# A change to a kernel

A Trainium2 kernel in raw Bass. Each change is traced through the code before it is run; then its result is given, and at the end why.

## The inputs

From the reference program:

~~~python
kernel_name = 'mk_lm_tower_d1_tok_ids512_r4_312ec1'
~~~

The reference program's inputs, by name, type and shape:

~~~text
x: int32 [128, 128]
L0_tok_pos_table: float32 [512, 128]
L0_tok_nest_table: float32 [16, 128]
L0_tok_seg_table: float32 [8, 128]
L0_tok_W: float32 [384, 128]
L0_attn_wq: float32 [128, 8, 64]
L0_attn_bq: float32 [8, 64]
L0_attn_wk: float32 [128, 8, 64]
L0_attn_bk: float32 [8, 64]
L0_attn_wv: float32 [128, 8, 64]
L0_attn_bv: float32 [8, 64]
L0_attn_wo: float32 [8, 64, 128]
L0_attn_bo: float32 [128]
L0_ffn_router_w: float32 [8, 128]
L0_ffn_router_b: float32 [8]
L0_ffn_fc1_w: float32 [8, 512, 128]
L0_ffn_fc1_b: float32 [8, 512]
L0_ffn_fc2_w: float32 [8, 128, 256]
L0_ffn_fc2_b: float32 [8, 128]
~~~

## The kernel

This version passes the check below. Parts that the changes do not touch are left out, as marked.

~~~python
import numpy as np
import concourse.bass as bass
from concourse import mybir
from concourse.alu_op_type import AluOpType as ALU
from contextlib import ExitStack
S = 128
D = 128
HEADS, HD = 8, 64
PAIRS = HEADS // 2
NEST, SEG = 16, 8
PARTS = 3
CODES = PARTS * (NEST + SEG)
EXPERTS, HID = 8, 256
FC1 = 2 * HID
GB = 4
OB = 2 * GB
NEG_INF = -10000000000.0
HUGE = 3.0e38
EPS = 1e-5
# ... lines 20 to 27 stand in the diff
    for k in range(OB):
        half, n = k // GB, k % GB
# ... lines 30 to 35 stand in the diff
        steps.append(("value", half + 1, n))
        late("mix", k - 1)
        steps.append(("exp", k, 0))
        steps.append(("key", half + 1, n))
        if n == 0:
            late("route_ranks", g - 1)
        elif n == 1:
            late("route_norm", g)
            steps.append(("onehot", half + 2))
        elif n == 2:
            late("route_normT", g)
        elif n == 3:
            late("route_logits", g)
        late("mixT", k - 1)
        steps.append(("exp", k, 1))
        if n == 0:
            late("route_rows", g - 1)
            late("scatter", g - 1, 0)
        elif n == 1:
            steps.append(("embed", half + 2))
            steps.append(("residual", half + 1))
            late("route_weight", g - 1)
            late("route_scale", g)
        elif n == 2:
            steps.append(("norm", half + 2))
            late("scatter", g - 1, 1)
# ... lines 62 to 71 stand in the diff
def build(nc, a, out, hmid, codes_dram, xs, ys, spare, nseq):
    F32, F32R, BF16, I32 = mybir.dt.float32, mybir.dt.float32r, mybir.dt.bfloat16, mybir.dt.int32
# ... lines 74 to 76 left out
    octets = nseq // OB
    chunks = 4 if nseq == 128 else 2
    per_chunk = octets // chunks
# ... lines 80 to 85 stand in the diff
            return ctx.enter_context(nc.sbuf_tensor(name, shape, dt))
        def sem(name):
            return ctx.enter_context(nc.semaphore(name))
        led = []
        def led_sem(name):
            s = sem(name)
            led.append(s)
            return s
        ident = sb("ident", [128, 128])
# ... lines 95 to 115 left out
        xT_hi = [sb(f"xT_hi{i}", [D, GB * S], F32R) for i in range(2)]
        xT_lo = [sb(f"xT_lo{i}", [D, GB * S], F32R) for i in range(2)]
# ... lines 118 to 121 left out
        def scratch(room, parts, cols, dt=F32):
            at = taken[room]
# ... lines 124 to 137 left out
        masked = [sb(f"masked{i}", [S, HEADS, S]) for i in range(2)]
        neg_max = [sb(f"neg_max{i}", [S, HEADS]) for i in range(2)]
        probs = [sb(f"probs{i}", [S, HEADS, S]) for i in range(2)]
        sums = [sb(f"sums{i}", [S, HEADS]) for i in range(2)]
        inv_sums = sb("inv_sums", [S, HEADS])
        probsT = sb("probsT", [S, HEADS, S])
# ... lines 144 to 147 left out
        earlier = sb("earlier", [128, 128], BF16)
        ones = sb("ones", [128, 128], BF16)
# ... lines 150 to 163 left out
        rows_all = sb("rows_all", [S, 2, per_chunk * OB], I32)
        weights_all = sb("weights_all", [S, 2, per_chunk * OB])
        ends = sb("ends", [1, EXPERTS], I32)
        tile_no = sb("tile_no", [1, TILES]); tiles_f = sb("tiles_f", [1, EXPERTS]); tiles_i = sb("tiles_i", [1, EXPERTS], I32)
        tiles_end = sb("tiles_end", [1, EXPERTS]); passed = masked[0][0:1].rearrange("p a b -> p (a b)")[:, 0:TILES * EXPERTS].rearrange("p (t e) -> p t e", e=EXPERTS)
        tab = sb("tab", [1, 4, TILES]); tile_row = sb("tile_row", [1, TILES], I32); tile_expert = sb("tile_expert", [1, TILES], I32)
        zeros = sb("zeros", [S, D])
        w1_hi = sb("w1_hi", [D, EXPERTS * FC1], F32R); w1_lo = sb("w1_lo", [D, EXPERTS * FC1], F32R)
        w1_raw = [kT[1], qT[1]]
# ... lines 173 to 185 stand in the diff
        s_codes_out = sem("s_codes_out"); s_pool = sem("s_pool"); s_dve = sem("s_dve"); s_table_ps = sem("s_table_ps")
        s_table = sem("s_table"); s_whi = sem("s_whi"); s_wlo = sem("s_wlo"); s_out = sem("s_out")
        codes_in = [led_sem("codes_in0"), led_sem("codes_in1")]
        onehot_ready = led_sem("onehot_ready"); embed_full = led_sem("embed_full"); embedded = led_sem("embedded")
        moments_ready = led_sem("moments_ready"); normed_ready = led_sem("normed_ready"); normT_full = led_sem("normT_full")
        xhi_ready = led_sem("xhi_ready"); xlo_ready = led_sem("xlo_ready")
        qk_full = led_sem("qk_full"); qk_ready = led_sem("qk_ready"); v_full = led_sem("v_full"); v_ready = led_sem("v_ready")
        scores_full = led_sem("scores_full"); masked_ready = led_sem("masked_ready"); max_ready = led_sem("max_ready")
        probs_ready = led_sem("probs_ready"); pTa_full = led_sem("pTa_full"); pTb_full = led_sem("pTb_full")
        pTa_ready = led_sem("pTa_ready"); pTb_ready = led_sem("pTb_ready"); mix_full = led_sem("mix_full")
        mixed_ready = led_sem("mixed_ready"); mixT_full = led_sem("mixT_full"); mixT_ready = led_sem("mixT_ready")
        project_full = led_sem("project_full"); h2_ready = led_sem("h2_ready")
        h2_stored = [led_sem("h2_stored0"), led_sem("h2_stored1")]
        var_ready = led_sem("var_ready"); var2_ready = led_sem("var2_ready"); rstd_ready = led_sem("rstd_ready"); rstd2_ready = led_sem("rstd2_ready")
        bn_done = led_sem("bn_done"); inv_ready = led_sem("inv_ready"); h2_part = led_sem("h2_part")
        p_own = sem("p_own")
        residual_ready = led_sem("residual_ready")
        bn2_done = led_sem("bn2_done"); moments2_ready = led_sem("moments2_ready"); normed2_ready = led_sem("normed2_ready")
        x2T_full = led_sem("x2T_full"); x2T_ready = led_sem("x2T_ready"); logits_full = led_sem("logits_full")
        logits_ready = led_sem("logits_ready"); top_ready = led_sem("top_ready"); top_at_ready = led_sem("top_at_ready")
        top_no_ready = led_sem("top_no_ready"); gap_ready = led_sem("gap_ready"); chosen_ready = led_sem("chosen_ready")
        picked_ready = led_sem("picked_ready"); gap_exp_ready = led_sem("gap_exp_ready")
        gap_one_ready = led_sem("gap_one_ready"); weight0_ready = led_sem("weight0_ready"); weight1_ready = led_sem("weight1_ready")
        weights_kept = led_sem("weights_kept"); ranks_full = led_sem("ranks_full"); ranks_ready = led_sem("ranks_ready")
        filled_step = led_sem("filled_step"); rows_a = led_sem("rows_a"); rows_b = led_sem("rows_b"); rows_c = led_sem("rows_c")
        row_ready = led_sem("row_ready"); rows_kept = led_sem("rows_kept"); filled_next = led_sem("filled_next")
# ... lines 212 to 242 stand in the diff
                sp.sem_inc(s, LEAD)
            sp.dma_start(x_raw[:], a["x"]).then_inc(s_x, 16)
# ... lines 245 to 264 left out
            for n in range(EXPERTS):
                sp.dma_start(xs[EXPERTS * R + n * S:EXPERTS * R + (n + 1) * S], zeros[:]).then_inc(s_trash, 16)
            sp.wait_ge(s_trash, 16 * EXPERTS)
            sp.wait_ge(s_bparts, 1)
            for n in range(PARTS):
                sp.dma_start(b1_parts[n:n + 1].rearrange("p (e n) -> p e n", e=EXPERTS), b_parts[n * EXPERTS:(n + 1) * EXPERTS, 0:FC1]).then_inc(s_bmoved, 16)
                sp.dma_start(b2_parts[n:n + 1].rearrange("p (e n) -> p e n", e=EXPERTS), b_parts[n * EXPERTS:(n + 1) * EXPERTS, FC1:]).then_inc(s_bmoved, 16)
# ... lines 272 to 274 left out
            sp.dma_start(cd[nseq:nseq + OB], codes_sb[0:OB]).then_inc(s_codes_out, 16)
            sp.wait_ge(s_codes_out, 32)
            def load_codes(G, par):
# ... lines 278 to 285 stand in the diff
                        load_codes(2 * o + 3, 1)
                    if st[0] == "route_norm":
                        G = 2 * o + st[1]
                        sp.wait_ge(h2_ready, LEAD + GB * (G + 1))
                        sp.dma_start(hview[G], h2[st[1] % 2][:]).then_inc(h2_stored[st[1] % 2], 16)
            def pad(c):
                sp.wait_ge(ends_ready, LEAD + c + 1)
                carry_wait(sp)
                for e in range(EXPERTS):
                    end = sp.value_load(ends[0:1, e:e + 1], min_val=0, max_val=EXPERTS * R - S)
                    sp.dma_start(xs[bass.ds(end, S)], zeros[:]).then_inc(padded, 16)
# ... lines 297 to 344 stand in the diff
            def link(ins):
                own[0] += 1
# ... lines 347 to 368 left out
            def step(o, st):
# ... lines 370 to 408 left out
                elif kind == "route_rows":
                    G, par = 2 * o + i, i % 2
                    pool.wait_ge(row_ready, LEAD + G + 1)
                    carry_wait(pool)
                    pool.tensor_copy(rows_all[:, :, bass.ds(place(o, i), GB)], row[par][:]).then_inc(rows_kept, 1)
                elif kind == "scatter":
                    par, k = i % 2, st[2]
                    for j in range(GB):
                        pool.indirect_dma_start(xs, bass.IndirectOffsetOnAxis(ap=row[par][:, k, j:j + 1].bitcast(U32), axis=0),
                                                normed2[par][:, j], None).then_inc(scattered[par], 16)
                elif kind == "route_weight":
                    G = 2 * o + i
                    pool.wait_ge(weight1_ready, LEAD + G + 1)
                    carry_wait(pool)
                    pool.tensor_copy(weights_all[:, :, bass.ds(place(o, i), GB)], weight[:]).then_inc(weights_kept, 1)
# ... lines 424 to 473 stand in the diff
            for n in range(EXPERTS):
                act.dma_start(ys[n * R:(n + 1) * R].rearrange("(p r) d -> p r d", p=S),
                              zeros[:].unsqueeze(1).broadcast_to([S, R // S, D])).then_inc(s_yzero, 16)
            act.dma_start(ys[EXPERTS * R:].rearrange("(p r) d -> p r d", p=S),
# ... lines 478 to 480 left out
            nc.scalar.copy(w_hi[:], w_raw[:]).then_inc(s_whi, 1)
            act.wait_ge(s_whi, 2)
            act.wait_ge(s_w1, 16 * 5)
            for n in range(2):
# ... lines 485 to 509 stand in the diff
                    G, par = 2 * o + i, i % 2
                    act.wait_ge(normT_full, LEAD + G + 1)
                    act.wait_ge(v_full, LEAD + GB * (G - 1))
                    act.wait_ge(qk_full, LEAD + 2 * PAIRS * (G - 1))
                    nc.scalar.copy(xT_hi[par][:], ps[:, ROT]).then_inc(xhi_ready, 1)
                elif kind in ("query", "key"):
                    G, par, pair = 2 * o + i, i % 2, st[2]
                    n = 2 * pair + (kind == "key")
                    act.wait_ge(qk_full, LEAD + 2 * PAIRS * G + n + 1)
                    if n == 0:
                        act.wait_ge(scores_full, LEAD + GB * (G - 1))
                    if kind == "query":
                        nc.scalar.activation(qT[par][:, pair], ps[:, QK], ACT.Identity, bias=bias_q8[:, pair:pair + 1],
                                             scale=HD ** -0.5).then_inc(qk_ready, 1)
                    else:
                        nc.scalar.activation(kT[par][:, pair], ps[:, QK], ACT.Identity, bias=bias_qk[:, 1, pair:pair + 1],
                                             scale=1.0).then_inc(qk_ready, 1)
                elif kind == "exp":
                    b, par, half = OB * o + i, i % 2, st[2]
                    if half == 0:
# ... lines 530 to 535 stand in the diff
                    if half == 1:
                        ins.then_inc(probs_ready, 1)
                elif kind == "probsT":
                    b = OB * o + i
                    act.wait_ge(pTa_full, LEAD + b + 1)
                    act.wait_ge(mix_full, LEAD + b)
                    nc.scalar.copy(probsT[:, 0:4], ps[:, PROBST]).then_inc(pTa_ready, 1)
                elif kind == "route_ranks":
                    G = 2 * o + i
                    act.wait_ge(gap_ready, LEAD + G + 1)
                    act.wait_ge(weight1_ready, LEAD + G)
                    nc.scalar.activation(gap_exp[:], gap[:], ACT.Exp).then_inc(gap_exp_ready, 1)
                elif kind == "mixT":
                    b = OB * o + i
                    act.wait_ge(mixT_full, LEAD + b + 1)
                    act.wait_ge(project_full, LEAD + b)
# ... lines 552 to 567 stand in the diff
            def link(ins):
                own[0] += 1
# ... lines 570 to 617 left out
            for n in range(2):
                dve.wait_ge(s_w1hi, n + 1)
                cols = slice(n * EXPERTS * FC1 // 2, (n + 1) * EXPERTS * FC1 // 2)
# ... lines 621 to 638 left out
            def step(o, st):
# ... lines 640 to 782 left out
            def table(c):
# ... lines 784 to 799 left out
                link(V.tensor_reduce(tab[:, 1], passed[:], AX, ALU.add))
                link(V.tensor_tensor(tab[:, 1], tile_no[:], tab[:, 1], ALU.subtract))
                link(V.tensor_scalar(tab[:, 1], tab[:, 1], float(S), None, ALU.mult))
                link(V.scalar_tensor_tensor(tab[:, 1], tab[:, 0], float(R), tab[:, 1], ALU.mult, ALU.add))
# ... lines 804 to 851 stand in the diff
            pe.wait_ge(s_w, 16 * 4)
            T.matmul(ps[:, ROT, 0:D], posT[:], w_emb[:, 0], start=True, stop=True, skip_group_check=True)
            T.matmul(ps[0:CODES, ROT, D:2 * D], nestT[:], w_emb[:, 1], start=False, stop=False, skip_group_check=True)
            T.matmul(ps[0:CODES, ROT, D:2 * D], segT[:], w_emb[:, 2], start=False, stop=True, skip_group_check=True).then_inc(s_table_ps, 1)
# ... lines 856 to 863 left out
            def step(o, st, last_rot):
# ... lines 865 to 895 left out
                elif kind in ("query", "key"):
                    pair = st[2]
# ... lines 898 to 902 left out
                    cols = slice(pair * 128, (pair + 1) * 128)
                    three(ps[:, QK], w_hi[:, w, cols], w_lo[:, w, cols], xT_hi[par][:], xT_lo[par][:]).then_inc(qk_full, 1)
                elif kind == "value":
# ... lines 906 to 909 left out
                    cols = slice(j * S, (j + 1) * S)
                    three(ps[:, ROT], xT_hi[par][:, cols], xT_lo[par][:, cols], w_hi[:, 2], w_lo[:, 2]).then_inc(v_full, 1)
                elif kind == "scores":
# ... lines 913 to 916 left out
                    cols = slice(j * S, (j + 1) * S)
                    for pair in range(PAIRS):
                        for e in range(2):
                            rows = slice(e * HD, (e + 1) * HD)
# ... lines 921 to 969 left out
                elif kind == "route_ranks":
                    wait_rot()
                    pe.wait_ge(picked_ready, LEAD + G + 1)
                    n = GB * EXPERTS
# ... lines 974 to 1018 stand in the diff
                for st in steps:
                    step(o, st, before)
                    if st[0] in ROT_STEPS:
# ... lines 1022 to 1037 stand in the diff
    nc = bacc.Bacc("TRN2", target_bir_lowering=False, num_devices=1)
    i = {k: np.asarray(v) for k, v in i.items()}
    nseq = i["x"].shape[0]
    nest, seg = i["L0_tok_nest_table"].T, i["L0_tok_seg_table"].T
# ... lines 1042 to 1057 left out
    a = {k: nc.dram_tensor("in_" + k, v.shape, mybir.dt.from_np(v.dtype), kind="ExternalInput").ap() for k, v in laid.items()}
    out = nc.dram_tensor("out_h", (nseq, S, D), mybir.dt.float32, kind="ExternalOutput").ap()
# ... lines 1060 to 1066 stand in the diff
    r = run(nc, [{"in_" + k: v for k, v in laid.items()}], core_ids=[0])
    return r.results[0]["out_h"]
~~~

## The check

Each version is built for the chip and then run in the instruction-level simulator with its race detector on. The run must end, and the outputs must be finite and agree with the reference within bounds. A version can fail by a data race, a semaphore race, a deadlock, NaN or inf, wrong values, a read of memory that it has not written, or a refusal by the build. The simulator fills memory that was never written with NaN and refuses most reads of bytes that still belong to an earlier tile.

## Change 1, to the kernel above

~~~diff
--- before.py
+++ after.py
@@ -20,8 +20,11 @@
 TABLE_STEPS = 13
 SW_LEAD = 16
 LEAD = 64
-def octet_steps(previous):
+def octet_steps(previous, combine):
     steps = []
+    def combining(*step):
+        if combine:
+            steps.append(step)
     def late(*step):
         if step[1] >= 0 or previous:
             steps.append(step)
@@ -30,6 +33,15 @@
         g = half - 1
         steps.append(("scores", k))
         late("project", k - 2)
+        if k == 0:
+            combining("total_load", 0)
+            combining("total_load", 1)
+            combining("total_rows", 0)
+        if k == 5:
+            combining("total_store", 0)
+        combining("gather", k)
+        if k > 0:
+            combining("total", k - 1)
         steps.append(("query", half + 1, n))
         steps.append(("max", k))
         late("probsT", k - 1)
@@ -62,10 +74,14 @@
         elif n == 3:
             steps.append(("normT", half + 2))
             late("route_choose", g)
+    combining("total", OB - 1)
+    combining("total_store", 1)
     return steps
+def combine_steps():
+    return [st for st in octet_steps(False, True) if st not in octet_steps(False, False)]
 def last_steps():
     return [(st[0], st[1] + (OB if st[0] in ("project", "probsT", "mix", "mixT") else 2), *st[2:])
-            for st in octet_steps(True) if st[1] < 0]
+            for st in octet_steps(True, False) if st[1] < 0]
 def first_steps():
     return ([(w, g) for g in range(2) for w in ("onehot", "embed", "norm", "normT")] + [("residual", 0)] +
             [(w, 0, n) for n in range(PAIRS) for w in ("query", "value", "key")])
@@ -80,6 +96,7 @@
     U32 = mybir.dt.uint32
     R = per_chunk * OB * S + S
     TILES = 2 * per_chunk * OB + EXPERTS
+    QUADS = TILES // 4
     ctx = ExitStack()
     with ctx:
         def sb(name, shape, dt=F32):
@@ -173,13 +190,15 @@
         w2 = sb("w2", [128, EXPERTS * 2 * D])
         b_mask = sb("b_mask", [PARTS * EXPERTS, PARTS])
         b1_parts = sb("b1_parts", [PARTS, EXPERTS * FC1], BF16); b2_parts = sb("b2_parts", [PARTS, EXPERTS * D], BF16)
-        xt = [sb(f"xt{i}", [S, D]) for i in range(4)]
-        x3_hi = [sb(f"x3_hi{i}", [D, S], F32R) for i in range(2)]; x3_lo = [sb(f"x3_lo{i}", [D, S], F32R) for i in range(2)]
-        gate = [sb(f"gate{i}", [S, HID]) for i in range(2)]; act_out = [sb(f"act_out{i}", [S, HID]) for i in range(2)]
-        actT = [sb(f"actT{i}", [128, 2, S]) for i in range(2)]
-        y = [sb(f"y{i}", [S, D]) for i in range(4)]
+        gate = [sb(f"gate{i}", [S, HID]) for i in range(2)]
+        xt = [probs[0][:, i * GB:(i + 1) * GB] for i in range(2)]
+        y = [probs[1][:, i * GB:(i + 1) * GB] for i in range(2)]
+        x3_hi = [xT_hi[0], sb("x3_hi", [D, GB * S], F32R)]; x3_lo = [xT_lo[0], sb("x3_lo", [D, GB * S], F32R)]
+        act_out = [masked[1][:, 2 * i:2 * i + 2].rearrange("p a s -> p (a s)") for i in range(4)]
+        actT = [probsT[:, 2 * i:2 * i + 2] for i in range(4)]
         rows_now = sb("rows_now", [S, 2, OB], I32); weights_now = sb("weights_now", [S, 2, OB])
-        y_rows = sb("y_rows", [S, 2, OB, D]); h_back = sb("h_back", [S, OB, D])
+        y_rows = [sb(f"y_rows{i}", [S, 2, D]) for i in range(4)]
+        total = [sb(f"total{i}", [S, GB, D]) for i in range(2)]
         ps = ctx.enter_context(nc.psum_tensor("ps", [128, 8, 512], F32))
         SCORES, PROBST, MIX, MIXT, QK, ROT = 0, 2, 4, 5, 6, 7
         s_const = sem("s_const"); s_x = sem("s_x"); s_w = sem("s_w"); s_wqkv = sem("s_wqkv"); s_codes = sem("s_codes")
@@ -212,31 +231,32 @@
         scattered = [sem("scattered0"), sem("scattered1")]
         filled_start = led_sem("filled_start"); ends_ready = led_sem("ends_ready"); padded = led_sem("padded")
         table_own = led_sem("table_own"); table_ready = led_sem("table_ready")
-        xt_in = [led_sem(f"xt_in{i}") for i in range(4)]
+        xt_in = [led_sem(f"xt_in{i}") for i in range(2)]
         x3T_full = led_sem("x3T_full"); x3hi_ready = led_sem("x3hi_ready"); x3lo_ready = led_sem("x3lo_ready")
         fc1_full = led_sem("fc1_full"); gate_ready = led_sem("gate_ready"); act_ready = led_sem("act_ready")
         actT_full = led_sem("actT_full"); actT_ready = led_sem("actT_ready"); fc2_full = led_sem("fc2_full")
-        y_ready = led_sem("y_ready"); y_stored = [led_sem(f"y_stored{i}") for i in range(4)]
+        y_ready = led_sem("y_ready"); y_stored = [led_sem(f"y_stored{i}") for i in range(2)]
         rows_now_ready = led_sem("rows_now_ready"); weights_now_ready = led_sem("weights_now_ready")
-        y_in = sem("y_in"); h_in = led_sem("h_in"); half_total = led_sem("half_total"); total_ready = led_sem("total_ready")
-        out_stored = led_sem("out_stored")
+        y_in = [sem(f"y_in{i}") for i in range(4)]
+        h_in = [led_sem("h_in0"), led_sem("h_in1")]; half_total = led_sem("half_total"); total_ready = led_sem("total_ready")
+        out_stored = [led_sem("out_stored0"), led_sem("out_stored1")]
         s_w1 = sem("s_w1"); s_w1hi = sem("s_w1hi"); s_w1lo = sem("s_w1lo"); s_bias = sem("s_bias"); s_bparts = sem("s_bparts")
         s_bmoved = sem("s_bmoved"); s_zero = sem("s_zero"); s_yzero = sem("s_yzero"); wait_carried = sem("wait_carried"); s_trash = sem("s_trash"); s_pool2 = sem("s_pool2")
         block = ctx.enter_context(nc.Block())
         hview = hmid.rearrange("(g j) s d -> g s j d", j=GB)
         def carry_wait(eng):
             eng.sem_inc(wait_carried, 1)
-        XB, HB, AB, YB = 0, 2, 4, 6
-        def each_tile(eng, c, tile, kinds, lags):
-            def at(q, m):
-                tile(c, q, m, [x for x, lag in zip(kinds, lags) if 0 <= 4 * q + m - lag < TILES])
-            for m in range(4):
-                at(0, m)
-            with eng.Fori(1, TILES // 4) as q:
-                for m in range(4):
-                    tile(c, q, m, kinds)
-            for m in range(max(lags)):
-                at(TILES // 4, m)
+        XB, HB, AB, YB = 0, 1, 5, 7
+        def each_quad(eng, c, quad):
+            with eng.Fori(0, QUADS // 2 - 1) as pair:
+                quad(c, pair, 0)
+                quad(c, pair, 1)
+            quad(c, QUADS // 2 - 1, 0)
+            quad(c, QUADS // 2 - 1, 1, last=True)
+        def each_chunk(eng, chunk):
+            chunk(0, False)
+            with eng.Fori(1, chunks) as c:
+                chunk(c, True)
         @block.sync
         def _(sp):
             for s in led:
@@ -278,8 +298,10 @@
                 sp.wait_ge(onehot_ready, LEAD + G - 1)
                 sp.dma_start(code_rows[par][0:PARTS * NEST], codes_dram[0:1, bass.ds(G * GB * S, GB * S)].broadcast_to([PARTS * NEST, GB * S])).then_inc(codes_in[par], 16)
                 sp.dma_start(code_rows[par][PARTS * NEST:CODES], codes_dram[1:2, bass.ds(G * GB * S, GB * S)].broadcast_to([PARTS * SEG, GB * S])).then_inc(codes_in[par], 16)
-            def octet(o, steps):
+            def octet(o, c, steps):
                 for st in steps:
+                    if st[0] in ("total_load", "total_store"):
+                        combine(o - per_chunk, c - 1, st)
                     if st == ("scores", 0):
                         load_codes(2 * o + 2, 0)
                     if st == ("scores", 4):
@@ -297,48 +319,55 @@
                 sp.wait_ge(padded, LEAD + 16 * EXPERTS * (c + 1))
                 for par in range(2):
                     sp.wait_ge(scattered[par], SW_LEAD + 16 * 2 * GB * per_chunk * (c + 1))
+                for slot in range(4):
+                    sp.wait_ge(y_in[slot], SW_LEAD + 64 * per_chunk * c)
                 sp.wait_ge(table_ready, LEAD + 2 * (c + 1))
-            def tile(c, q, m, load=True, store=True):
-                i = 4 * q
-                n = c * TILES + i + m
-                if load:
-                    sp.wait_ge(x3T_full, LEAD + n - 3)
-                    carry_wait(sp)
-                    first = sp.value_load(tile_row[0:1, bass.ds(i + m, 1)], min_val=0, max_val=EXPERTS * R + EXPERTS * S - S)
-                    sp.dma_start(xt[m][:], xs[bass.ds(first, S)]).then_inc(xt_in[m], 16)
-                if store:
-                    sp.wait_ge(y_ready, LEAD + n - 3)
-                    carry_wait(sp)
-                    first = sp.value_load(tile_row[0:1, bass.ds(i + m - 4, 1)], min_val=0, max_val=EXPERTS * R + EXPERTS * S - S)
-                    sp.dma_start(ys[bass.ds(first, S)], y[m][:]).then_inc(y_stored[m], 16)
-            def combine(o):
-                sp.wait_ge(out_stored, LEAD + 16 * o)
-                sp.dma_start(h_back[:], hmid.rearrange("(o j) s d -> o s j d", j=OB)[o]).then_inc(h_in, 16)
-                sp.wait_ge(total_ready, LEAD + 2 * (o + 1))
-                sp.dma_start(out.rearrange("(o j) s d -> o s j d", j=OB)[o], h_back[:]).then_inc(out_stored, 16)
+            def row_of(c, tile):
+                return sp.value_load(tile_row[0:1, bass.ds(tile, 1)], min_val=0, max_val=EXPERTS * R + EXPERTS * S - S)
+            def load_quad(c, pair, z):
+                sp.wait_ge(x3T_full, LEAD + c * QUADS + 2 * pair + z - 1)
+                carry_wait(sp)
+                for j in range(4):
+                    first = row_of(c, 8 * pair + 4 * z + j)
+                    sp.dma_start(xt[z][:, j], xs[bass.ds(first, S)]).then_inc(xt_in[z], 16)
+            def quad(c, pair, z, last=False):
+                if not (isinstance(pair, int) and pair == QUADS // 2 - 1):
+                    load_quad(c, pair + 1, z)
+                sp.wait_ge(y_ready, LEAD + c * QUADS + 2 * pair + z + 1)
+                carry_wait(sp)
+                for j in range(4):
+                    first = row_of(c, 8 * pair + 4 * z + j)
+                    sp.dma_start(ys[bass.ds(first, S)], y[z][:, j]).then_inc(y_stored[z], 16)
+            def combine(o, c, st):
+                half = st[1]
+                if st[0] == "total_load":
+                    sp.wait_ge(out_stored[half], LEAD + 16 * o)
+                    for par in range(2):
+                        sp.wait_ge(h2_stored[par], LEAD + 16 * per_chunk * (c + 1))
+                    sp.dma_start(total[half][:], hmid.rearrange("(o h j) s d -> o h s j d", h=2, j=GB)[o, half]).then_inc(h_in[half], 16)
+                else:
+                    sp.wait_ge(total_ready, LEAD + OB * o + GB * (half + 1))
+                    sp.dma_start(out.rearrange("(o h j) s d -> o h s j d", h=2, j=GB)[o, half], total[half][:]).then_inc(out_stored[half], 16)
             load_codes(0, 0)
             load_codes(1, 1)
             sp.wait_ge(s_yzero, 16 * (EXPERTS + 1))
-            with sp.Fori(0, chunks) as c:
-                octet(c * per_chunk, octet_steps(False))
+            def chunk(c, before):
+                octet(c * per_chunk, c, octet_steps(False, before))
                 if per_chunk > 1:
                     with sp.Fori(1, per_chunk) as i:
-                        octet(c * per_chunk + i, octet_steps(True))
-                octet(c * per_chunk + per_chunk - 1, last_steps())
+                        octet(c * per_chunk + i, c, octet_steps(True, before))
+                octet(c * per_chunk + per_chunk - 1, c, last_steps())
                 pad(c)
-                for m in range(4):
-                    tile(c, 0, m, store=False)
-                with sp.Fori(1, TILES // 4) as q:
-                    for m in range(4):
-                        tile(c, q, m)
-                for m in range(4):
-                    tile(c, TILES // 4, m, load=False)
-                for par in range(2):
-                    sp.wait_ge(h2_stored[par], LEAD + 16 * per_chunk * (c + 1))
-                carry_wait(sp)
-                with sp.Fori(0, per_chunk) as i:
-                    combine(c * per_chunk + i)
-            sp.wait_ge(out_stored, LEAD + 16 * octets)
+                for z in range(2):
+                    load_quad(c, 0, z)
+                each_quad(sp, c, quad)
+            each_chunk(sp, chunk)
+            with sp.Fori(0, per_chunk) as i:
+                for st in combine_steps():
+                    if st[0] in ("total_load", "total_store"):
+                        combine((chunks - 1) * per_chunk + i, chunks - 1, st)
+            for half in range(2):
+                sp.wait_ge(out_stored[half], LEAD + 16 * octets)
         @block.gpsimd
         def _(pool):
             own = [0]
@@ -424,50 +453,60 @@
             def place(o, i):
                 return (2 * local[0] + i) * GB
             local = [0]
+            def combine(o, c, i, st):
+                if st[0] == "total_rows":
+                    for z in range(2):
+                        pool.wait_ge(y_stored[z], LEAD + 64 * (QUADS // 2) * (c + 1))
+                    for slot in range(4):
+                        pool.wait_ge(y_in[slot], SW_LEAD + 64 * o)
+                    carry_wait(pool)
+                    pool.tensor_copy(rows_now[:], rows_all[:, :, bass.ds(i * OB, OB)]).then_inc(rows_now_ready, 1)
+                    pool.wait_ge(total_ready, LEAD + OB * o)
+                    pool.wait_ge(rows_now_ready, LEAD + o + 1)
+                    carry_wait(pool)
+                    pool.tensor_copy(weights_now[:], weights_all[:, :, bass.ds(i * OB, OB)]).then_inc(weights_now_ready, 1)
+                    pool.wait_ge(weights_now_ready, LEAD + o + 1)
+                elif st[0] == "gather":
+                    j = st[1]
+                    pool.wait_ge(total_ready, LEAD + OB * o + j - 3)
+                    carry_wait(pool)
+                    for k in range(2):
+                        pool.indirect_dma_start(y_rows[j % 4][:, k], None, ys,
+                                                bass.IndirectOffsetOnAxis(ap=rows_now[:, k, j:j + 1].bitcast(U32), axis=0)).then_inc(y_in[j % 4], 16)
             pool.wait_ge(s_zero, 1)
-            for n, s in enumerate(scattered + [y_in]):
+            for n, s in enumerate(scattered + y_in):
                 pool.dma_start(spare[n:n + 1], zeros[0:1]).then_inc(s, SW_LEAD)
             pool.wait_ge(s_wqkv, 16 * 8)
             pool.wait_ge(s_pool, 1)
             for st in first_steps():
                 step(0, st)
-            with pool.Fori(0, chunks) as c:
+            def octet(c, i, steps):
+                local[0] = i
+                for st in steps:
+                    step(c * per_chunk + i, st)
+                    combine((c - 1) * per_chunk + i, c - 1, i, st)
+            def chunk(c, before):
                 pool.wait_ge(table_ready, LEAD + 2 * c)
                 pool.wait_ge(filled_next, LEAD + 2 * per_chunk * c)
                 pool.wait_ge(ends_ready, LEAD + c)
                 carry_wait(pool)
                 pool.tensor_copy(filled[:, 0], region[:]).then_inc(filled_start, 1)
                 pool.wait_ge(filled_start, LEAD + c + 1)
-                local[0] = 0
-                for st in octet_steps(False):
-                    step(c * per_chunk, st)
+                octet(c, 0, octet_steps(False, before))
                 if per_chunk > 1:
                     with pool.Fori(1, per_chunk) as i:
-                        local[0] = i
-                        for st in octet_steps(True):
-                            step(c * per_chunk + i, st)
-                local[0] = per_chunk - 1
-                for st in last_steps():
-                    step(c * per_chunk + per_chunk - 1, st)
+                        octet(c, i, octet_steps(True, before))
+                steps = last_steps()
+                n = steps.index(("route_ranks", 1)) + 1
+                octet(c, per_chunk - 1, steps[:n])
                 pool.wait_ge(filled_next, LEAD + 2 * per_chunk * (c + 1))
                 carry_wait(pool)
                 pool.tensor_copy(ends[:], filled[0:1, 0]).then_inc(ends_ready, 1)
-                for m in range(4):
-                    pool.wait_ge(y_stored[m], LEAD + 16 * (TILES // 4) * (c + 1))
-                carry_wait(pool)
-                with pool.Fori(0, per_chunk) as i:
-                    o = c * per_chunk + i
-                    pool.wait_ge(y_in, SW_LEAD + 16 * 2 * OB * o)
-                    carry_wait(pool)
-                    pool.tensor_copy(rows_now[:], rows_all[:, :, bass.ds(i * OB, OB)]).then_inc(rows_now_ready, 1)
-                    pool.wait_ge(total_ready, LEAD + 2 * o)
-                    pool.wait_ge(rows_now_ready, LEAD + o + 1)
-                    carry_wait(pool)
-                    pool.tensor_copy(weights_now[:], weights_all[:, :, bass.ds(i * OB, OB)]).then_inc(weights_now_ready, 1)
-                    for j in range(OB):
-                        for k in range(2):
-                            pool.indirect_dma_start(y_rows[:, k, j], None, ys,
-                                                    bass.IndirectOffsetOnAxis(ap=rows_now[:, k, j:j + 1].bitcast(U32), axis=0)).then_inc(y_in, 16)
+                octet(c, per_chunk - 1, steps[n:])
+            each_chunk(pool, chunk)
+            with pool.Fori(0, per_chunk) as i:
+                for st in combine_steps():
+                    combine((chunks - 1) * per_chunk + i, chunks - 1, i, st)
         @block.scalar
         def _(act):
             act.wait_ge(s_zero, 1)
@@ -485,25 +524,21 @@
                 nc.scalar.copy(w1_hi[:, n * EXPERTS * FC1 // 2:(n + 1) * EXPERTS * FC1 // 2],
                                w1_raw[n][:].rearrange("p a b -> p (a b)")).then_inc(s_w1hi, 1)
             act.wait_ge(s_w1lo, 2)
-            def tile(c, q, m, kinds):
-                i = 4 * q
-                n = c * TILES + i
-                if "x" in kinds:
-                    k, par = n + m, m % 2
-                    act.wait_ge(x3T_full, LEAD + k + 1)
-                    act.wait_ge(fc1_full, LEAD + k - 1)
-                    nc.scalar.copy(x3_hi[par][:], ps[:, XB + par, 0:S]).then_inc(x3hi_ready, 1)
-                if "h" in kinds:
-                    k, par = n + m - 1, (m - 1) % 2
-                    act.wait_ge(fc1_full, LEAD + k + 1)
-                    act.wait_ge(act_ready, LEAD + k - 1)
-                    nc.scalar.activation(gate[par][:], ps[:, HB + par, 0:HID], ACT.Silu).then_inc(gate_ready, 1)
-                if "y" in kinds:
-                    k, par, slot = n + m - 3, (m - 3) % 2, (m - 3) % 4
-                    act.wait_ge(fc2_full, LEAD + k + 1)
-                    turn = c * (TILES // 4) + (q if m == 3 else q - 1)
-                    act.wait_ge(y_stored[slot], LEAD + 16 * turn)
-                    nc.scalar.copy(y[slot][:], ps[:, YB + par, 0:D]).then_inc(y_ready, 1)
+            chunk_now = [0]
+            def halve(c, pair, z):
+                act.wait_ge(x3T_full, LEAD + c * QUADS + 2 * pair + z + 1)
+                nc.scalar.copy(x3_hi[z][:], ps[:, XB]).then_inc(x3hi_ready, 1)
+            def quad(c, pair, z, last=False):
+                Q, n = c * QUADS + 2 * pair + z, c * TILES + 8 * pair + 4 * z
+                for j in range(4):
+                    act.wait_ge(fc1_full, LEAD + n + j + 1)
+                    act.wait_ge(act_ready, LEAD + n + j - 1)
+                    nc.scalar.activation(gate[j % 2][:], ps[:, HB + j, 0:HID], ACT.Silu).then_inc(gate_ready, 1)
+                    if j == 1 and not last:
+                        halve(c, pair + z, 1 - z)
+                act.wait_ge(fc2_full, LEAD + n + 4)
+                act.wait_ge(y_stored[z], LEAD + 64 * (c * (QUADS // 2) + pair))
+                nc.scalar.copy(y[z], ps[:, YB]).then_inc(y_ready, 1)
             def step(o, st):
                 kind, i = st[0], st[1]
                 if kind == "normT":
@@ -530,6 +565,9 @@
                         act.wait_ge(max_ready, LEAD + b + 1)
                         act.wait_ge(pTb_full, LEAD + b - 1)
                         act.wait_ge(mixed_ready, LEAD + b - 1)
+                        if i == 1:
+                            for z in range(2):
+                                act.wait_ge(y_stored[z], LEAD + 64 * (QUADS // 2) * chunk_now[0])
                     for n in range(half * PAIRS, (half + 1) * PAIRS):
                         ins = nc.scalar.activation(probs[par][:, n], masked[par][:, n], ACT.Exp, bias=neg_max[par][:, n:n + 1],
                                                    scale=1.0, accum_out=sums[par][:, n:n + 1])
@@ -552,16 +590,19 @@
                     nc.scalar.copy(mixedT[:], ps[:, MIXT]).then_inc(mixT_ready, 1)
             for st in first_steps():
                 step(0, st)
-            with act.Fori(0, chunks) as c:
-                for st in octet_steps(False):
+            def chunk(c, before):
+                chunk_now[0] = c
+                for st in octet_steps(False, before):
                     step(c * per_chunk, st)
                 if per_chunk > 1:
                     with act.Fori(1, per_chunk) as i:
-                        for st in octet_steps(True):
+                        for st in octet_steps(True, before):
                             step(c * per_chunk + i, st)
                 for st in last_steps():
                     step(c * per_chunk + per_chunk - 1, st)
-                each_tile(act, c, tile, ("x", "h", "y"), (0, 1, 3))
+                halve(c, 0, 0)
+                each_quad(act, c, quad)
+            each_chunk(act, chunk)
         @block.vector
         def _(dve):
             own = [0]
@@ -804,48 +845,62 @@
                 assert n[0] == TABLE_STEPS
                 V.tensor_copy(tile_row[:], tab[:, 1]).then_inc(table_ready, 1)
                 V.tensor_scalar(tile_expert[:], tab[:, 0], float(EXPERTS - 1), None, ALU.min).then_inc(table_ready, 1)
-            def tile(c, q, m, kinds):
-                i = 4 * q
-                n = c * TILES + i
-                if "x" in kinds:
-                    k, par = n + m, m % 2
-                    dve.wait_ge(x3hi_ready, LEAD + k + 1)
-                    V.tensor_tensor(x3_lo[par][:], ps[:, XB + par, 0:S], x3_hi[par][:].bitcast(F32), ALU.subtract).then_inc(x3lo_ready, 1)
-                if "h" in kinds:
-                    k, par = n + m - 1, (m - 1) % 2
-                    dve.wait_ge(gate_ready, LEAD + k + 1)
-                    dve.wait_ge(actT_full, LEAD + k - 1)
-                    V.tensor_tensor(act_out[par][:], gate[par][:], ps[:, HB + par, HID:FC1], ALU.mult).then_inc(act_ready, 1)
-                if "a" in kinds:
-                    k, par = n + m - 2, m % 2
-                    dve.wait_ge(actT_full, LEAD + k + 1)
-                    dve.wait_ge(fc2_full, LEAD + k - 1)
-                    V.tensor_copy(actT[par][:], ps[:, AB + par, 0:HID].rearrange("p (a s) -> p a s", a=2)).then_inc(actT_ready, 1)
+            def rest(c, pair, z):
+                Q = c * QUADS + 2 * pair + z
+                dve.wait_ge(x3hi_ready, LEAD + Q + 1)
+                V.tensor_tensor(x3_lo[z][:], ps[:, XB], x3_hi[z][:].bitcast(F32), ALU.subtract).then_inc(x3lo_ready, 1)
+            def quad(c, pair, z, last=False):
+                n = c * TILES + 8 * pair + 4 * z
+                def act(j):
+                    dve.wait_ge(gate_ready, LEAD + n + j + 1)
+                    V.tensor_tensor(act_out[j], gate[j % 2][:], ps[:, HB + j, HID:FC1], ALU.mult).then_inc(act_ready, 1)
+                def actT_out(j):
+                    dve.wait_ge(actT_full, LEAD + n + j + 1)
+                    if j == 0:
+                        dve.wait_ge(fc2_full, LEAD + n)
+                    V.tensor_copy(actT[j], ps[:, AB + j % 2, 0:HID].rearrange("p (a s) -> p a s", a=2)).then_inc(actT_ready, 1)
+                act(0)
+                act(1)
+                actT_out(0)
+                if not last:
+                    rest(c, pair + z, 1 - z)
+                act(2)
+                actT_out(1)
+                act(3)
+                actT_out(2)
+                actT_out(3)
+            def add(o, j):
+                half = j // GB
+                dve.wait_ge(y_in[j % 4], SW_LEAD + 32 * (2 * o + half + 1))
+                if j % GB == 0:
+                    dve.wait_ge(h_in[half], LEAD + 16 * (o + 1))
+                if j == 0:
+                    dve.wait_ge(weights_now_ready, LEAD + o + 1)
+                rows = total[half][:, j % GB]
+                V.scalar_tensor_tensor(rows, y_rows[j % 4][:, 0], weights_now[:, 0, j:j + 1], rows, ALU.mult, ALU.add).then_inc(half_total, 1)
+                dve.wait_ge(half_total, LEAD + OB * o + j + 1)
+                V.scalar_tensor_tensor(rows, y_rows[j % 4][:, 1], weights_now[:, 1, j:j + 1], rows, ALU.mult, ALU.add).then_inc(total_ready, 1)
             link(V.memset(tab[:, 3], 0.0))
             for st in first_steps():
                 step(0, st)
-            with dve.Fori(0, chunks) as c:
-                for st in octet_steps(False):
-                    step(c * per_chunk, st)
+            def octet(c, i, steps):
+                for st in steps:
+                    step(c * per_chunk + i, st)
+                    if st[0] == "total":
+                        add((c - 1) * per_chunk + i, st[1])
+            def chunk(c, before):
+                octet(c, 0, octet_steps(False, before))
                 if per_chunk > 1:
                     with dve.Fori(1, per_chunk) as i:
-                        for st in octet_steps(True):
-                            step(c * per_chunk + i, st)
-                for st in last_steps():
-                    step(c * per_chunk + per_chunk - 1, st)
+                        octet(c, i, octet_steps(True, before))
+                octet(c, per_chunk - 1, last_steps())
                 table(c)
-                each_tile(dve, c, tile, ("x", "h", "a"), (0, 1, 2))
-                with dve.Fori(0, per_chunk) as i:
-                    o = c * per_chunk + i
-                    dve.wait_ge(y_in, SW_LEAD + 16 * 2 * OB * (o + 1))
-                    dve.wait_ge(h_in, LEAD + 16 * (o + 1))
-                    dve.wait_ge(weights_now_ready, LEAD + o + 1)
-                    for k in range(2):
-                        for j in range(OB):
-                            ins = V.scalar_tensor_tensor(h_back[:, j], y_rows[:, k, j], weights_now[:, k, j:j + 1],
-                                                         h_back[:, j], ALU.mult, ALU.add)
-                        ins.then_inc(total_ready, 1)
-                        dve.wait_ge(total_ready, LEAD + 2 * o + k + 1)
+                rest(c, 0, 0)
+                each_quad(dve, c, quad)
+            each_chunk(dve, chunk)
+            with dve.Fori(0, per_chunk) as i:
+                for j in range(OB):
+                    add((chunks - 1) * per_chunk + i, j)
         @block.tensor
         def _(pe):
             T = nc.tensor
@@ -974,45 +1029,58 @@
                     T.matmul(ps[:, ROT, 0:n], earlier[:], picked[:].rearrange("p j e -> p (j e)"), start=True, stop=True)
                     T.matmul(ps[:, ROT, n:2 * n], ones[:], picked[:].rearrange("p j e -> p (j e)"), start=True,
                              stop=True).then_inc(ranks_full, 1)
-            def tile(c, q, m, kinds):
-                i = 4 * q
-                n = c * TILES + i
-                if "x" in kinds:
-                    k, par = n + m, m % 2
-                    pe.wait_ge(xt_in[m], LEAD + 16 * (c * (TILES // 4) + q + 1))
-                    pe.wait_ge(x3lo_ready, LEAD + k - 1)
-                    T.transpose(ps[:, XB + par, 0:S], xt[m][:], ident[:]).then_inc(x3T_full, 1)
-                if "h" in kinds:
-                    k, par = n + m - 1, (m - 1) % 2
-                    e = pe.value_load(tile_expert[0:1, bass.ds(i + m - 1, 1)], min_val=0, max_val=EXPERTS - 1)
-                    pe.wait_ge(act_ready, LEAD + k - 1)
-                    cols = bass.ds(e * FC1, FC1)
-                    T.matmul(ps[:, HB + par], ones[0:PARTS], b1_parts[:, cols], start=True, stop=False)
-                    pe.wait_ge(x3lo_ready, LEAD + k + 1)
-                    T.matmul(ps[:, HB + par], x3_hi[par][:], w1_hi[:, cols], start=False, stop=False)
-                    T.matmul(ps[:, HB + par], x3_lo[par][:], w1_hi[:, cols], start=False, stop=False)
-                    T.matmul(ps[:, HB + par], x3_hi[par][:], w1_lo[:, cols], start=False, stop=True).then_inc(fc1_full, 1)
-                if "a" in kinds:
-                    k, par = n + m - 2, m % 2
-                    pe.wait_ge(act_ready, LEAD + k + 1)
-                    pe.wait_ge(actT_ready, LEAD + k - 1)
+            def rows_in(c, pair, z):
+                Q = c * QUADS + 2 * pair + z
+                pe.wait_ge(xt_in[z], LEAD + 64 * (c * (QUADS // 2) + pair + 1))
+                for j in range(4):
+                    ins = T.transpose(ps[:, XB, j * S:(j + 1) * S], xt[z][:, j], ident[:])
+                ins.then_inc(x3T_full, 1)
+            def quad(c, pair, z, last=False):
+                Q, n = c * QUADS + 2 * pair + z, c * TILES + 8 * pair + 4 * z
+                expert = {}
+                def fc1(j):
+                    expert[j] = e = pe.value_load(tile_expert[0:1, bass.ds(8 * pair + 4 * z + j, 1)], min_val=0, max_val=EXPERTS - 1)
+                    cols, rows = bass.ds(e * FC1, FC1), slice(j * S, (j + 1) * S)
+                    if j == 0:
+                        pe.wait_ge(x3lo_ready, LEAD + Q + 1)
+                    T.matmul(ps[:, HB + j], ones[0:PARTS], b1_parts[:, cols], start=True, stop=False)
+                    T.matmul(ps[:, HB + j], x3_hi[z][:, rows], w1_hi[:, cols], start=False, stop=False)
+                    T.matmul(ps[:, HB + j], x3_lo[z][:, rows], w1_hi[:, cols], start=False, stop=False)
+                    T.matmul(ps[:, HB + j], x3_hi[z][:, rows], w1_lo[:, cols], start=False, stop=True).then_inc(fc1_full, 1)
+                def transpose(j):
+                    pe.wait_ge(act_ready, LEAD + n + j + 1)
                     for half in range(2):
-                        ins = T.transpose(ps[:, AB + par, half * S:(half + 1) * S], act_out[par][:, half * 128:(half + 1) * 128], ident[:])
+                        ins = T.transpose(ps[:, AB + j % 2, half * S:(half + 1) * S], act_out[j][:, half * 128:(half + 1) * 128], ident[:])
                     ins.then_inc(actT_full, 1)
-                if "y" in kinds:
-                    k, par = n + m - 3, (m - 3) % 2
-                    e = pe.value_load(tile_expert[0:1, bass.ds(i + m - 3, 1)], min_val=0, max_val=EXPERTS - 1)
-                    pe.wait_ge(y_ready, LEAD + k - 1)
-                    T.matmul(ps[:, YB + par, 0:D], ones[0:PARTS], b2_parts[:, bass.ds(e * D, D)], start=True, stop=False)
-                    pe.wait_ge(actT_ready, LEAD + k + 1)
+                def fc2(j):
+                    e = expert[j]
+                    dst = ps[:, YB, j * D:(j + 1) * D]
+                    if j == 0:
+                        pe.wait_ge(y_ready, LEAD + Q)
+                    pe.wait_ge(actT_ready, LEAD + n + j + 1)
+                    T.matmul(dst, ones[0:PARTS], b2_parts[:, bass.ds(e * D, D)], start=True, stop=False)
                     for half in range(2):
-                        ins = T.matmul(ps[:, YB + par, 0:D], actT[par][:, half], w2[:, bass.ds(e * 2 * D + half * D, D)],
+                        ins = T.matmul(dst, actT[j][:, half], w2[:, bass.ds(e * 2 * D + half * D, D)],
                                        start=False, stop=(half == 1))
                     ins.then_inc(fc2_full, 1)
+                fc1(0)
+                fc1(1)
+                if not last:
+                    rows_in(c, pair + z, 1 - z)
+                transpose(0)
+                fc1(2)
+                transpose(1)
+                fc2(0)
+                fc1(3)
+                transpose(2)
+                fc2(1)
+                transpose(3)
+                fc2(2)
+                fc2(3)
             ROT_STEPS = ("embed", "normT", "value", "project", "route_normT", "route_logits", "route_ranks")
             pe.wait_ge(s_w1, 16 * 5)
             pe.wait_ge(s_bmoved, 16 * 2 * PARTS)
-            last_rot = [st for st in octet_steps(True) if st[0] in ROT_STEPS][-1]
+            last_rot = [st for st in octet_steps(True, False) if st[0] in ROT_STEPS][-1]
             def next_octet(st):
                 return (st[0], st[1] - (OB if st[0] == "project" else 2), *st[2:])
             def run(o, steps, before):
@@ -1022,16 +1090,18 @@
                         before = st
             run(0, first_steps(),
                 ("value", -1, 3))
-            with pe.Fori(0, chunks) as c:
-                run(c * per_chunk, octet_steps(False), ("value", 0, 3))
+            def chunk(c, before):
+                run(c * per_chunk, octet_steps(False, before), ("value", 0, 3))
                 if per_chunk > 1:
                     with pe.Fori(1, per_chunk) as i:
-                        run(c * per_chunk + i, octet_steps(True), next_octet(last_rot))
+                        run(c * per_chunk + i, octet_steps(True, before), next_octet(last_rot))
                 run(c * per_chunk + per_chunk - 1, last_steps(), last_rot)
                 pe.wait_ge(ranks_ready, LEAD + 2 * per_chunk * (c + 1))
                 pe.wait_ge(table_ready, LEAD + 2 * (c + 1))
-                each_tile(pe, c, tile, ("x", "h", "a", "y"), (0, 1, 2, 3))
-                pe.wait_ge(y_ready, LEAD + TILES * (c + 1))
+                rows_in(c, 0, 0)
+                each_quad(pe, c, quad)
+                pe.wait_ge(y_ready, LEAD + QUADS * (c + 1))
+            each_chunk(pe, chunk)
 def kernel(**i):
     import concourse.bacc as bacc
     from concourse.bass_utils import run_bass_kernel_spmd as run
@@ -1060,7 +1130,7 @@
     hmid = nc.dram_tensor("hmid", (nseq, S, D), mybir.dt.float32, kind="Internal").ap()
     rows = EXPERTS * ((nseq // (4 if nseq == 128 else 2)) * S + S) + EXPERTS * S
     xs = nc.dram_tensor("xs", (rows, D), mybir.dt.float32, kind="Internal").ap()
-    spare = nc.dram_tensor("spare", (3, D), mybir.dt.float32, kind="Internal").ap()
+    spare = nc.dram_tensor("spare", (6, D), mybir.dt.float32, kind="Internal").ap()
     ys = nc.dram_tensor("ys", (rows, D), mybir.dt.float32, kind="Internal").ap()
     codes = nc.dram_tensor("codes", (2, (nseq + OB) * S), mybir.dt.bfloat16, kind="Internal").ap()
     build(nc, a, out, hmid, codes, xs, ys, spare, nseq)
~~~

### Trace

1. The hunks, in order.
   - Step lists: `octet_steps` gains `combine`, emitting `total_load`, `total_rows`, `gather`, `total`, `total_store`.
   - Buffers: `xt` becomes halves of `probs[0]`, `y` halves of `probs[1]`, `act_out` quarters of `masked[1]`, `actT` quarters of `probsT`. `x3_hi[0]`/`x3_lo[0]` become `xT_hi[0]`/`xT_lo[0]`. `y_rows` has 4 slots, `total` has 2.
   - Semaphores: `xt_in` and `y_stored` 2 each, `y_in` 4, `h_in` and `out_stored` 2 each.
   - PSUM: XB 0, HB 1-4, AB 5-6, YB 7.
   - Sync: quad loads and stores; the combine for chunk c-1 runs inside chunk c.
   - Pool: gathers interleaved; `ends` written earlier.
   - Scalar, vector, tensor: quads of four tiles; per-sequence `add`; a new wait in `exp`.
   - `spare` grows to 6 rows.

2. Counts. TILES = 16·per_chunk + 8, so QUADS = 4·per_chunk + 2, always even. With per_chunk 4, QUADS = 18: the loop covers pairs 0..7, then pair 8 is written out. `halve`, `rest` and `rows_in` use `(pair + z, 1 - z)`: (0,0) leads to (0,1), and (0,1) to (1,0). Only the final quad has `last=True`. Sync prefetches pair+1 everywhere except the integer last pair. Every quad is loaded once.

3. Space. Removed: xt, x3, act_out, actT and y at 2048 B each, y_rows 8192, h_back 4096, in all 22528 B. Added: x3 4096, y_rows 4096, total 4096, in all 12288 B. SBUF shrinks. `spare` needs 2 + 4 = 6 rows, and has them.

4. Is `xT_hi[0]` dead during the expert phase? At an octet's end the prepared groups are 2 and 3. Group 2 (parity 0) gets its query, value and key steps at half 1, n = 0..3, all before the phase. Group 3 (`normT` at half 1) lives in parity 1. So `xT_hi[0]` is consumed and `xT_hi[1]` is live but untouched. The write in `halve` waits on `x3T_full`, behind the last projection on the tensor queue, whose matmuls complete in program order as the Trainium skill's TensorE page says. Closed.

5. Can sync load `probs[0]` while its old contents are needed? For pair 0 the `x3T_full` wait is trivial. `pad` however waits `table_ready, LEAD + 2 * (c + 1)`, incremented by vector after its last steps, which follow the copies of transposed probabilities from sequence 6. Closed. Reuse: load of quad 2 waits for count c·QUADS + 1, so quad 0 is transposed. In the next chunk, `exp` of sequence 0 waits on `max_ready`, behind `scores_full`, behind all expert transposes.

6. `probs[1]` as `y`: scalar writes after `fc2_full`, so sequence 7's reads are over. Can sequence 1 of the next chunk overwrite `y` while its store still reads it? The added wait is `y_stored[z], LEAD + 64 * (QUADS // 2) * chunk_now[0]`. For c = 1 this asks for 64·9, all four DMAs of nine quads per slot. It sits under `i == 1`, the first use of parity 1. Within a chunk, the copy of slot z at pair 1 waits for 64 more, the full count of pair 0. Closed. No other DMA can fill these counts, since the next store needs the next `y_ready`.

7. `masked[1]` and `probsT`. `act(0)` waits `gate_ready`, behind scalar's last `exp`. Rewriting `act_out[0]` follows `actT_out(3)`, which waits for all four transposes. `actT` slot 0 waits `fc2_full, LEAD + n`, covering all four old slots. In the next chunk both are written only behind tensor work issued after the experts. `gate[j % 2]` waits `act_ready n+j-1`, so tile j-2 is multiplied.

8. PSUM by bank.
   - Bank 0: rewritten by `rows_in` after `fc1(0)` waited `x3lo_ready Q+1`; scalar and vector read it in turn.
   - Banks 1-4: next quad's `fc1(j)` follows `transpose(3)`, which waited `act_ready n+4`.
   - Banks 5-6: `transpose(2)` follows `fc2(0)`, which waited `actT_ready n+1`; `transpose(3)` follows `fc2(1)`.
   - Bank 7: `fc2(0)` waits `y_ready LEAD+Q`. Four groups share the bank, but each finishes before the next start; clearing bits leaves data intact, as the Trainium skill's PSUM page says.
   
   Entry: bank 6's last key copy precedes the gate copy on scalar, and `transpose(1)` waits on `act_ready`. Banks 0-1 are released by `table_ready`. Exit: `y_ready QUADS*(c+1)`. No bank is met by two engines.

9. Does the quad order deadlock? Tensor issues fc1 0, 1, `rows_in`, transpose 0, fc1 2, transpose 1, fc2 0. Vector: act 0, 1, actT 0, `rest`, act 2, actT 1, act 3, actT 2, 3. Scalar: gate 0, 1, `halve`, gate 2, 3, y. Quad 1's rows come from the preload, quad 2's from sync's quad 0, which needs only quad 0 transposed. All needs point backwards.

10. Gathers. Gather j waits `total_ready 8o + j - 3`: j = 4 needs one total, which frees slot 0. Each adds 32. Vector wants 32·(2o+1) for j = 0..3 and 32·(2o+2) for 4..7. These are full counts with nothing else in flight on the slot, as the Trainium skill's DMA page requires. `rows_now` is rewritten after all slots reach 64·o; `weights_now` after `total_ready 8o`.

11. Does the current chunk overwrite `rows_all` before combine reads it? Octet i's `route_rows` has steps -2 and -1, so it writes columns of octet i-1. Octet i's `total_rows` reads columns i at k = 0. Columns i are overwritten only in octet i+1, or in the last steps. Same for weights.

12. DRAM. Scatter for the next chunk could hit `xs` still being loaded, but pool's `total_rows` at k = 0 waits for all `y_stored` before any scatter. `ys` rewrites follow `pad`'s wait for `y_in` 64·per_chunk·c. `hmid` is read after `h2_stored` for the previous chunk, before that chunk's successors store anything; later octets repeat an already met wait.

13. `ends` now precedes the last scatters. Padding begins at `end`, beyond the filled rows, and the loads still wait for `scattered`. The wait on `filled_next` needs its increment by `route_ranks` 1 or outside pool; that line is left out. The printed `route_rows`, `scatter` and `route_weight` do not increment it, so nothing printed blocks it.

14. Combine order: `total` k-1 comes one position after its gather. Store 0 sits at k = 5, after total 3 at k = 4; store 1 at the end. Loads for the next octet wait on `out_stored[half] 16·o`, issued earlier. The tail uses `combine_steps`, the same order. No cycle.

15. Operand forms: `copy(y[z], ps[:, YB])` is [128,4,128] from 512 columns, the form of the `probsT` copy; gathers stay between SBUF and DRAM.

16. No fault survives. The riskiest access is the scalar write of `probs[1]` over `y`, closed by the `y_stored` wait in `exp`. Residual risk lies in the left-out `filled_next` and scratch placement lines. The forecast is a pass.

Verdict before the run: it passes the check (chance of passing: 82 in 100).

### Result

The version passed the check.

## Why change 1 passed

A near version failed with a data race:

~~~text
PsumBankConflict: PSUM bank conflict (core 0): PE WRITE(ps) and the earlier DVE READ(ps) both use PSUM bank 5, partitions 0-31, and nothing orders them: the earlier instruction is DVE instruction #718 and engine PE is only synchronized with DVE instructions through #717.
Prior Instruction I-5518 : DVE TensorCopy wait:S[fc2_full]>=R[DVE_tmp_5515] out=[dt.float32@probsT_set:[[1024, 128], [1, 256]]] in=[dt.float32@ps_set+2560:[[4096, 128], [1, 256]]]  update:S[actT_ready]++1
[cut]
~~~

From that version to this one:

~~~diff
--- before.py
+++ after.py
@@ -859,5 +859,5 @@
                     if j == 0:
                         dve.wait_ge(fc2_full, LEAD + n)
-                    V.tensor_copy(actT[j], ps[:, AB + j // 2, (j % 2) * HID:(j % 2 + 1) * HID].rearrange("p (a s) -> p a s", a=2)).then_inc(actT_ready, 1)
+                    V.tensor_copy(actT[j], ps[:, AB + j % 2, 0:HID].rearrange("p (a s) -> p a s", a=2)).then_inc(actT_ready, 1)
                 act(0)
                 act(1)
@@ -1051,6 +1051,5 @@
                     pe.wait_ge(act_ready, LEAD + n + j + 1)
                     for half in range(2):
-                        at = (j % 2) * HID + half * S
-                        ins = T.transpose(ps[:, AB + j // 2, at:at + S], act_out[j][:, half * 128:(half + 1) * 128], ident[:])
+                        ins = T.transpose(ps[:, AB + j % 2, half * S:(half + 1) * S], act_out[j][:, half * 128:(half + 1) * 128], ident[:])
                     ins.then_inc(actT_full, 1)
                 def fc2(j):
~~~

The tightest place is the vector copy `actT_out(0)`, which reads PSUM bank 5 (`AB`), against the next tensor transposes.

Tensor order is `transpose(0)`, `fc1(2)`, `transpose(1)`, `fc2(0)`. Before `transpose(1)` the only relevant wait is `act_ready, LEAD + n + j + 1` with j = 1. `act(1)` meets it, and vector issues `act(1)` before `actT_out(0)`. The copy may therefore still be reading.

The near version used `AB + j // 2`, so j = 0 and 1 shared bank 5 in separate columns. The message fits: input `ps_set+2560` is 5 × 512, output is `probsT_set` at offset 0, and PE was synchronized only through #717, likely `act(1)`, the instruction just before #718. The PE write is not named in the printed part, but is likely `transpose(1)`.

With `AB + j % 2`, `transpose(1)` writes bank 6. Bank 5 returns at `transpose(2)`, after `fc2(0)` waited `actT_ready, LEAD + n + j + 1`. Bank 6 returns at `transpose(3)`, after `fc2(1)`. In the next quad, banks 5 and 6 follow `fc2(2)` and `fc2(3)`.

The deciding rule is in the Trainium skill's PSUM page and the message: two engines may not touch one bank and quadrant together, disjoint columns included.

The trace in hindsight. Step 8 decided it: `transpose(2)` follows `fc2(0)`, `transpose(3)` follows `fc2(1)`, the same waits that keep banks 5 and 6 safe. It omits the next quad's `transpose(0)` and `transpose(1)`, which `fc2(2)` and `fc2(3)` cover, and gives entry reasons only for banks 0, 1 and 6. The recounts hold: 18 quads, 22528 B removed against 12288 B added, 64 per pair and slot. Step 16 ranked the reuse of `probs[1]` highest, whereas the near version broke at bank 5. Step 13 rested on the left-out `filled_next` line. For the simulator the pass settles that doubt and scratch placement. The chip was not run.

To carry over. When a pipelined tensor loop packs several transposes into PSUM, check for each write that tensor has already waited for the other engine's last read of that whole bank; separate columns do not help, and a wait met by an earlier instruction of the reader does not cover the read.
